# A change to a kernel

A Trainium2 kernel in raw Bass. Each change is traced through the code before it is run; then its result is given, and at the end why.

## The inputs

From the reference program:

~~~python
kernel_name = 'mk_audio_tower_d1_tok_audfeat512_r4_9cf363'
~~~

The reference program's inputs, by name, type and shape:

~~~text
x: float32 [64, 750, 2]
L0_tok_W: float32 [256, 128]
L0_tok_b: float32 [128]
L0_tok_gamma: float32 [128]
L0_tok_beta: float32 [128]
L0_attn_in_proj_w: float32 [384, 128]
L0_attn_in_proj_b: float32 [384]
L0_attn_out_proj_w: float32 [128, 128]
L0_attn_out_proj_b: float32 [128]
L0_attn_t: float32 [8]
L0_ffn_router_w: float32 [16, 128]
L0_ffn_gate_w: float32 [16, 128, 256]
L0_ffn_up_w: float32 [16, 128, 256]
L0_ffn_down_w: float32 [16, 256, 128]
~~~

## The kernel

This version passes the check below. Parts that the changes do not touch are left out, as marked.

~~~python
from contextlib import ExitStack
import numpy as np
import concourse.bass as bass
from concourse import mybir
F32 = mybir.dt.float32
U32 = mybir.dt.uint32
I32 = mybir.dt.int32
ALU = mybir.AluOpType
ACT = mybir.ActivationFunctionType
AX_X = mybir.AxisListType.X
P = 128
B = 64
S = 10
T = S // 2
D = 128
H = 8
DH = D // H
E = 16
F = 256
TOPK = 2
TOK = B * S
CHUNKS = S + 1
WROW = 2 * F + F
MAXB = TOK // P
NOV = (TOK * TOPK - E) // P
# ... lines 26 to 33 stand in the diff
FAR = -1e30
C_ID = 0
C_TRI = C_ID + P
C_ONE = C_TRI + P
C_HEAD = C_ONE + P
C_IOTA = C_HEAD + (2 * S - 1) * H
C_EBASE = C_IOTA + E
C_PAR = C_EBASE + TOPK * E
C_DIST = C_PAR + P
C_HALF = C_DIST + T * S
C_THR = C_HALF + T
C_BLK = C_THR + MAXB - 1
C_DST = C_BLK + NOV
C_TOK = C_DST + TOPK * T
C_WQKV = C_TOK + T
C_WOUT = C_WQKV + 3 * D
# ... lines 50 to 52 left out
C_END = C_BQKV + 3
def constants():
    p = np.arange(P)
    c = np.zeros((P, C_WQKV), np.float32)
    c[:, C_ID:C_ID + P] = np.eye(P)
    c[:, C_TRI:C_TRI + P] = p[:, None] < p[None, :]
# ... lines 59 to 65 stand in the diff
    c[:, C_HALF:C_HALF + T] = -0.5
    c[:, C_THR:C_THR + MAXB - 1] = P * np.arange(1, MAXB)
    c[:, C_BLK:C_BLK + NOV] = np.arange(NOV)
# ... lines 69 to 72 left out
def audio_tower(nc, first, rows_d, gb, t_head, table, toks, expert_w, out):
    with ExitStack() as ctx:
        def sb(name, shape, dt=F32):
            return ctx.enter_context(nc.sbuf_tensor(name, shape, dt))
        def sem(name):
            return ctx.enter_context(nc.semaphore(name))
        ps = ctx.enter_context(nc.psum_tensor("ps", [P, 8, 512], F32))
# ... lines 80 to 87 left out
        cst = sb("cst", [P, C_END])
        expW = sb("expW", [P, E * WROW])
# ... lines 90 to 99 left out
        hb = sb("hb", [P, T, D])
# ... lines 101 to 111 left out
        prod = sb("prod", [P, T, S * P])
        sT = sb("sT", [S * H, T, P])
        mx = sb("mx", [P, 2, H])
        den = sb("den", [P, 2, H])
        rden = sb("rden", [P, 2, H])
# ... lines 117 to 123 stand in the diff
        oh = sb("oh", [P, T, TOPK, E])
        count0 = sb("count0", [1, E])
        chosen = sb("chosen", [1, E])
# ... lines 127 to 129 left out
        spick = sb("spick", [P, T, TOPK, TOPK, E])
        slot = sb("slot", [P, T, TOPK], U32)
        ovm = sb("ovm", [1, E, MAXB - 1])
        nov = sb("nov", [1, E])
        novi = sb("novi", [1, E])
        eom = sb("eom", [1, NOV, E])
        eov = sb("eov", [1, NOV, E])
        eof = sb("eof", [1, NOV])
        eof2 = sb("eof2", [1, NOV])
        eob = sb("eob", [1, NOV])
        eor = sb("eor", [1, NOV])
# ... lines 141 to 161 stand in the diff
        in_ln = sem("in_ln")
        in_head = sem("in_head")
        in_table = sem("in_table")
        in_expert = sem("in_expert")
# ... lines 166 to 168 left out
        s_blank = sem("s_blank")
# ... lines 170 to 195 left out
        oT_ready = sem("oT_ready")
        a_ps = sem("a_ps")
# ... lines 198 to 204 stand in the diff
        wrc_ps = sem("wrc_ps")
        wrc_ready = sem("wrc_ready")
# ... lines 207 to 214 left out
        cnt_ps = sem("cnt_ps")
# ... lines 216 to 235 stand in the diff
        yt_ready = sem("yt_ready")
        comb_ps = sem("comb_ps")
        yb_in = [sem(f"yb_in{n}") for n in range(2)]
        fin_ready = sem("fin_ready")
        s_out = sem("s_out")
        ident = cst[:, C_ID:C_ID + P]
        outW = cst[:, C_WOUT:C_WOUT + D]
        routeW = cst[:, C_WROUTE:C_WROUTE + E]
        KEYS, VALUES, QUERIES = 0, 2, 6
# ... lines 245 to 256 stand in the diff
                query.rearrange("p (r b) -> p r b", r=2).unsqueeze(1).broadcast_to([P, b - a, 2, B]),
                kT[:, a * B:b * B].rearrange("p (k b) -> p k b", k=b - a).unsqueeze(2)
                .broadcast_to([P, b - a, 2, B]), ALU.mult)
# ... lines 260 to 271 left out
        def stream_ps(t):
# ... lines 273 to 281 stand in the diff
            sp.dma_start(xw[:, :], first).then_inc(in_first, 16)
            sp.dma_start(headT[:, :], t_head.partition_broadcast(2)).then_inc(in_head, 16)
            sp.wait_ge(s_blank, 2)
            sp.wait_ge(in_table, 16)
# ... lines 286 to 313 stand in the diff
            with sp.If(n_over > 1):
                with sp.Fori(1, NOV) as i:
# ... lines 316 to 331 stand in the diff
                nc.gpsimd.tensor_tensor(rstd[:, a:b], mve[:, a:b], cst[:, C_HALF + a:C_HALF + b],
# ... lines 333 to 337 left out
            nc.gpsimd.tensor_tensor(hb[:, :, :], h[:, :, :], gbo[:, 2, :].unsqueeze(1).broadcast_to([P, T, D]),
                                    ALU.add).then_inc(hb_ready, 1)
# ... lines 340 to 344 left out
            for t in range(T):
                pool.wait_ge(x2_ready, t + 1)
                nc.gpsimd.tensor_copy(pay[:, 1, t, 0:D], pay[:, 0, t, 0:D]).then_inc(twin_ready, 1)
                pool.wait_ge(w_ready, t + 1)
                pool.wait_ge(slot_ready, t + 1)
                for j in range(TOPK):
# ... lines 351 to 372 stand in the diff
            act.dma_start(tokB[0:1, :], rows_d).then_inc(in_rows, 16)
            act.dma_start(gbo[:, :, :].rearrange("p a d -> p (a d)"), gb.partition_broadcast(P)).then_inc(in_ln, 16)
            act.dma_start(cst[:, :], table).then_inc(in_table, 16)
# ... lines 376 to 381 left out
            nc.scalar.copy(wrc[:, :], ps[:, IDLE, 2 * P:2 * P + E]).then_inc(wrc_ready, 1)
            act.wait_ge(wor_ps, 1)
            nc.scalar.copy(wor[:, :], ps[:, IDLE, 3 * P:3 * P + E]).then_inc(wor_ready, 1)
            for t in range(0, T, 2):
                act.wait_ge(xnT_ps, t + 1)
                nc.scalar.copy(*twice(t)).then_inc(xnT_even, 1)
            act.wait_ge(qk_ps, 1)
            nc.scalar.activation(kT[:, :], ps[:, KEYS:KEYS + 2, :].rearrange("p a b -> p (a b)")[:, 0:TOK],
                                 ACT.Identity, bias=cst[:, C_BQKV + 1:C_BQKV + 2]).then_inc(k_ready, 1)
# ... lines 391 to 401 left out
            def take_heads(i):
                act.wait_ge(o_ps, i + 1)
                nc.scalar.activation(oT[:, i, :], ps[:, HEADS[i % 2], 0:P], ACT.Identity,
                                     bias=cst[:, C_BQKV + 2:C_BQKV + 3]).then_inc(oT_ready, 1)
            def take_residual():
                act.wait_ge(hbT_ps, 1)
                nc.scalar.copy(hbT[:, 0:4, :].rearrange("p t b -> p (t b)"), ps[:, HEADS[0], :])
                nc.scalar.copy(hbT[:, 4, :], ps[:, HEADS[1], 2 * P:3 * P]).then_inc(hbT_ready, 1)
            def normalised(t):
# ... lines 411 to 421 left out
                nc.scalar.activation(pay[:, 0, t, 0:D], stream_ps(t), ACT.Identity,
# ... lines 423 to 429 stand in the diff
                nc.scalar.activation(pay[:, 1, t, D + 1:D + 2], ed[:, t:t + 1], ACT.Copy,
                                     scale=pay[:, 0, t, D + 1:D + 2]).then_inc(w_ready, 1)
# ... lines 432 to 449 left out
            normalised(3)
# ... lines 451 to 491 stand in the diff
            def mark(ins):
                count[0] += 1
                ins.then_inc(dv, 1)
                return count[0]
            def need(step):
                dve.wait_ge(dv, step)
            nc.vector.memset(tokB[:, :], 0.0).then_inc(tokB_clear, 1)
# ... lines 499 to 505 stand in the diff
                    dve.wait_ge(proj_ps, t + 1)
                    got = mark(nc.vector.bn_stats(stats[:, t, :], ps[:, t, 0:D]))
# ... lines 508 to 514 left out
                nc.vector.tensor_scalar(mve[:, a:b], mv[:, a:b, 1], EPS_TOK, None, ALU.add).then_inc(var_ready, 1)
# ... lines 516 to 554 left out
            need(mark(nc.vector.tensor_tensor(
                bias[:, :, :].rearrange("r t (k h) -> r (t k) h", h=H),
# ... lines 557 to 563 stand in the diff
            def multiply(i, a, b):
                products(nc.vector, i, ps[:, QUERIES, i * P:(i + 1) * P], a, b).then_inc(prod_first, 1)
            def minus_max(i):
# ... lines 567 to 570 left out
                nc.vector.tensor_tensor(s, s, mx[:, b, :].unsqueeze(1).broadcast_to([P, S, H]),
                                        ALU.subtract).then_inc(sub_ready, 1)
# ... lines 573 to 589 left out
            def route(i):
# ... lines 591 to 595 left out
                nc.vector.tensor_tensor(
                    oh[:, i, :, :], cst[:, C_IOTA:C_IOTA + E].unsqueeze(1).broadcast_to([P, TOPK, E]),
                    topi[:, i, 0:TOPK].unsqueeze(2).broadcast_to([P, TOPK, E]), ALU.is_equal).then_inc(oh_ready, 1)
                nc.vector.tensor_tensor(gap[:, i:i + 1], top[:, i, 1:2], top[:, i, 0:1], ALU.subtract)
            def slots(t):
# ... lines 601 to 603 left out
                need(mark(nc.vector.tensor_tensor(
                    spick[:, t, :, :, :], oh[:, t, :, :].unsqueeze(2).broadcast_to([P, TOPK, TOPK, E]),
                    rank.unsqueeze(1).broadcast_to([P, TOPK, TOPK, E]), ALU.mult)))
# ... lines 607 to 612 stand in the diff
            minus_max(0)
# ... lines 614 to 625 left out
            weigh(3)
# ... lines 627 to 731 stand in the diff
            def keep_clock(n, bank=IDLE):
                for _ in range(n):
                    mm(ps[:, bank, 0:P], zeros[:, :], zeros[:, :], start=True, stop=True)
# ... lines 735 to 739 left out
            for t in range(T):
                mm(ps[:, t, 0:D], ones[:, :], tokB[:, 0:D], start=True, stop=False)
                for c in range(2):
                    a = (2 * t + c) * B
                    last = mm(ps[:, t, 0:D], xT[:, a:a + P], tokW[:, c, :], start=False, stop=(c == 1))
                last.then_inc(proj_ps, 1)
# ... lines 746 to 771 left out
            for k in range(S):
                last = values(k)
            last.then_inc(v_ps, 1)
            def scores(i, first=0, end=S):
# ... lines 776 to 786 left out
                for k in range(first, end):
# ... lines 788 to 790 left out
                    last = mm(o, cst[:, w:w + S * H], prod[:, i, k * P:(k + 1) * P], start=False, stop=(k == S - 1))
                if end == S:
                    last.then_inc(sT_ps, 1)
            def scores_T(i):
                pe.wait_ge(sT_ready, i + 1)
                nc.tensor.transpose(ps[:, SCORES[i], 0:S * H], sT[:, i, :],
                                    cst[0:S * H, C_ID:C_ID + S * H]).then_inc(scores_ps, 1)
            def residual_T():
                pe.wait_ge(q_ready, 1)
                pe.wait_ge(hb_ready, 1)
# ... lines 801 to 812 stand in the diff
                last.then_inc(o_ps, 1)
            def logits(i):
                mm(logits_ps(i), hbT[:, i, :], wrc[:, :], start=True, stop=False)
                pe.wait_ge(oT_ready, i + 1)
                mm(logits_ps(i), oT[:, i, :], wor[:, :], start=False, stop=True).then_inc(lg_ps, 1)
            def project(i):
                mm(stream_ps(i), ident, hb[:, i, :], start=True, stop=False)
                mm(stream_ps(i), oT[:, i, :], outW, start=False, stop=True).then_inc(a_ps, 1)
            def ranks(i):
                if i >= 1:
                    pe.wait_ge(slot_ready, i)
# ... lines 824 to 858 left out
            sum_keys(3)
# ... lines 860 to 947 stand in the diff
           L0_attn_out_proj_w, L0_attn_out_proj_b, L0_attn_t, L0_ffn_router_w, L0_ffn_gate_w,
# ... lines 949 to 961 left out
    data = {
        "first": _np.concatenate([x_t, tok_w], axis=1),
        "rows": _np.concatenate([_np.asarray(L0_tok_b), inb[:D]]).reshape(1, 2 * D),
        "gb": _np.concatenate([_np.asarray(v) for v in (L0_tok_gamma, L0_tok_beta, L0_attn_out_proj_b)]),
        "t_head": _np.asarray(L0_attn_t),
# ... lines 967 to 973 stand in the diff
    arrays, args = {}, []
    for name in _ARGS:
        v = a(data[name])
        arrays[name + "_dram"] = v
        args.append(nc.dram_tensor(name + "_dram", v.shape, _mybir.dt.from_np(v.dtype), kind="ExternalInput").ap())
# ... lines 979 to 982 left out
~~~

## The check

Each version is built for the chip and then run in the instruction-level simulator with its race detector on. The run must end, and the outputs must be finite and agree with the reference within bounds. A version can fail by a data race, a semaphore race, a deadlock, NaN or inf, wrong values, a read of memory that it has not written, or a refusal by the build. The simulator fills memory that was never written with NaN and refuses most reads of bytes that still belong to an earlier tile. The race detector takes semaphore waits and drains, with what follows from them, as order. Queue order serves between TensorE's matmuls and transposes, except in the row-tile case below; on another engine it does not order a compute instruction's write after an earlier compute instruction's read, whatever the distance. It also counts as data races, when nothing orders them, two engines on one PSUM bank and 32-partition quadrant, reads included; two matmuls from different row tiles of one tiling mode into one bank and quadrant; and two Pool instructions in which different Q7 cores both read or both write the same 16 partitions, the cores being counted from each operand's start partition. A wait on an engine's compute instruction covers its earlier compute instructions. Most reads of SBUF or PSUM bytes last written under another tensor's name are refused, padding included.

## Change 1, to the kernel above

~~~diff
--- before.py
+++ after.py
@@ -26,8 +26,9 @@
 BLK = E + 1
 ROWS = E * TOK
 ROW = D + 3
-TAIL = 4
-NBUF = 4
+TAIL = 5
+SENT = BLK - TAIL
+NEAR = 4
 FILL = 10
 EPS_TOK = 1e-3
 EPS_LN = 1e-5
@@ -59,7 +60,7 @@
     c[:, C_ONE:C_ONE + P] = 1.0
     c[:, C_HEAD + (S - 1) * H:C_HEAD + S * H] = (p[:, None] // DH == np.arange(H)[None, :]) * DH ** -0.5
     c[:, C_IOTA:C_IOTA + E] = np.arange(E)
-    c[0, C_EBASE:C_EBASE + E] = np.arange(E) * TOK
+    c[0, C_EBASE:C_EBASE + E] = np.arange(E) * TOK + 1
     c[0:2, C_PAR:C_PAR + P] = np.arange(2)[:, None] == p[None, :] // B
     q = 2 * np.arange(T)[None, :, None] + np.arange(2)[:, None, None]
     c[0:2, C_DIST:C_DIST + T * S] = (-(q - np.arange(S)[None, None, :]) ** 2.0).reshape(2, T * S)
@@ -117,7 +118,6 @@
         v = sb("v", [P, S * D])
         prodv = sb("prodv", [P, 3, S * D])
         oT = sb("oT", [P, T, P])
-        h2 = sb("h2", [P, T, D])
         pay = sb("pay", [P, TOPK, T, ROW])
         top = sb("top", [P, T, 8])
         topi = sb("topi", [P, T, 8], U32)
@@ -141,21 +141,22 @@
         eor2 = sb("eor2", [1, NOV])
         ctl = sb("ctl", [1, 1 + 2 * NOV], I32)
         blank = sb("blank", [P, FILL, ROW])
-        xs = sb("xs", [P, NBUF, ROW])
-        meta = sb("meta", [P, BLK + NOV, 3])
-        xsT = sb("xsT", [P, NBUF, P])
-        sg = sb("sg", [P, NBUF, F])
-        hid = sb("hid", [P, 2, F])
-        hidT = sb("hidT", [P, 2, 2, P])
-        ys = sb("ys", [P, NBUF, D])
-        yi = sb("yi", [P, NBUF], U32)
+        pose = sb("pose", [P, T, NEAR])
+        near = prod[:, 0:2, :].rearrange("p t c -> p (t c)").rearrange("p (t c) -> p t c", t=T)
+        xs = sb("xs", [P, BLK, ROW])
+        xsT = sb("xsT", [P, NEAR, P])
+        sg = sb("sg", [P, 3, F])
+        hidT = sb("hidT", [P, 3, F])
+        expO = sb("expO", [P, WROW])
+        ys = sb("ys", [P, SENT, D])
         yb = sb("yb", [P, T, TOPK, D])
-        iota = sb("iota", [P, TOK])
-        comb = sb("comb", [P, TAIL, TOK])
+        iota = sb("iota", [P, TOK + NEAR * P])
+        comb = prod[:, 2:T, :].rearrange("p t c -> p (t c)")[:, 0:TAIL * TOK].rearrange("p (n c) -> p n c", n=TAIL)
         yt = sb("yt", [P, TAIL, D])
         acc = sb("acc", [P, T, D])
         fin = sb("fin", [P, T, D])
-        disp = nc.dram_tensor("disp", [ROWS, ROW], F32).ap()
+        sent = nc.dram_tensor("sent", [ROWS + P, ROW], F32).ap()
+        disp = sent[1:1 + ROWS, :]
         ybuf = nc.dram_tensor("ybuf", [TOPK * TOK, D], F32).ap()
         in_first = sem("in_first")
         in_rows = sem("in_rows")
@@ -198,7 +199,6 @@
         al = sem("al")
         stats_ready = sem("stats_ready")
         x2_ready = sem("x2_ready")
-        h2_ready = sem("h2_ready")
         hbT_ps = sem("hbT_ps")
         hbT_ready = sem("hbT_ready")
         rs_ready = sem("rs_ready")
@@ -216,20 +216,22 @@
         slot_ready = sem("slot_ready")
         ctl_ready = sem("ctl_ready")
         s_disp = sem("s_disp")
-        xs_in = [sem(f"xs_in{u}") for u in range(NBUF)]
+        pose_ready = sem("pose_ready")
+        near_ready = sem("near_ready")
+        xg_ps = sem("xg_ps")
+        xg_ready = sem("xg_ready")
+        meta_in = sem("meta_in")
+        xs_in = [sem(f"xs_in{e}") for e in range(NEAR, BLK)]
+        over_in = sem("over_in")
         xs_over = sem("xs_over")
-        xs_used = sem("xs_used")
         xsT_ps = sem("xsT_ps")
         xsT_ready = sem("xsT_ready")
         g_ps = sem("g_ps")
         sg_ready = sem("sg_ready")
         hid_ready = sem("hid_ready")
-        hidT_ps = sem("hidT_ps")
-        hidT_ready = sem("hidT_ready")
         y_ps = sem("y_ps")
         y_ready = sem("y_ready")
-        y_taken = sem("y_taken")
-        y_out = [sem(f"y_out{u}") for u in range(NBUF)]
+        y_out = sem("y_out")
         in_toks = sem("in_toks")
         y_clear = sem("y_clear")
         comb_ready = sem("comb_ready")
@@ -245,12 +247,11 @@
         SCORES = (5, 0, 4, 3, 6)
         HEADS, ROUTE = (1, 7), 2
         IDLE = 5
-        FREED = 6
         ON_DVE = 3
-        GATE, ROWS_T, HID_T, RESULT = (0, 1, 3, 4), 5, 6, (7, 2)
-        FIRST_ROWS = (5, 6, 7)
+        NEAR_ROWS = 5
+        COMBINED = (0, 4)
+        GATE, ROWS_T, RESULT = (3, 6, 7), 2, (1, 5)
         HALVES = ((0, 3), (3, T))
-        SENT_Y = BLK - TAIL
         def products(engine, i, query, a=0, b=S):
             return engine.tensor_tensor(
                 prod[:, i, a * P:b * P].rearrange("p (k r b) -> p k r b", k=b - a, r=2),
@@ -273,9 +274,21 @@
             return ps[:, HEADS[t % 2], P:P + D]
         def ranks_ps():
             return ps[:, ROUTE, 0:TOPK * E]
-        OVER_ROWS = 3
         def combined(t):
-            return ps[:, (1, 5)[t // 4], (t % 4) * D:(t % 4 + 1) * D]
+            n = int(t >= HALVES[1][0])
+            c = (t - HALVES[n][0]) * D
+            return ps[:, COMBINED[n], c:c + D]
+        def base_matmuls(t):
+            nc.tensor.matmul(combined(t), ident, hb[:, t, :], start=t in (HALVES[0][0], HALVES[1][0]), stop=False,
+                             skip_group_check=True)
+            nc.tensor.matmul(combined(t), oT[:, t, :], outW, start=False, stop=True, skip_group_check=True)
+        def near_rows(a, b):
+            return ps[:, COMBINED[0], 3 * D:3 * D + P] if a == 0 else ps[:, NEAR_ROWS, a * P:b * P]
+        def landed(engine, e):
+            if e < NEAR:
+                engine.wait_ge(meta_in, 16)
+            else:
+                engine.wait_ge(xs_in[e - NEAR], 16)
         block = ctx.enter_context(nc.Block())
         @block.sync
         def _(sp):
@@ -286,28 +299,28 @@
             sp.dma_start(disp.rearrange("(p n r) c -> p n (r c)", p=P, r=FILL),
                          blank[:, :, :].rearrange("p r c -> p (r c)").unsqueeze(1)
                          .broadcast_to([P, ROWS // P // FILL, FILL * ROW])).then_inc(s_filled, 16)
-            for g in range(0, E, NBUF):
-                sp.dma_start(expW[:, g * WROW:(g + NBUF) * WROW],
-                             expert_w[:, g * WROW:(g + NBUF) * WROW]).then_inc(in_expert, 16)
+            for g in range(0, E, 4):
+                sp.dma_start(expW[:, g * WROW:(g + 4) * WROW],
+                             expert_w[:, g * WROW:(g + 4) * WROW]).then_inc(in_expert, 16)
             sp.dma_start(iota[:, :], toks.partition_broadcast(P)).then_inc(in_toks, 16)
             sp.wait_ge(zeros_set, 1)
             sp.dma_start(ybuf.rearrange("(p n) c -> p n c", p=P),
                          zeros[:, :].unsqueeze(1).broadcast_to([P, TOPK * T, D])).then_inc(y_clear, 16)
             sp.wait_ge(s_disp, 16 * T * TOPK)
-            for u in range(NBUF):
-                sp.dma_start(xs[:, u, :], disp[u * TOK:u * TOK + P, :]).then_inc(xs_in[u], 16)
-            with sp.Fori(1, E // NBUF) as g:
-                for u in range(NBUF):
-                    row = sp.snap((g * NBUF + u) * TOK)
-                    sp.wait_ge(xs_used, g * NBUF + (u - NBUF + 1))
-                    sp.dma_start(xs[:, u, :], disp[bass.ds(row, P), :]).then_inc(xs_in[u], 16)
+            def rows_in(e):
+                sp.dma_start(xs[:, e, :], disp[e * TOK:e * TOK + P, :]).then_inc(xs_in[e - NEAR], 16)
+            rows_in(NEAR)
+            sp.dma_start(xs[:, 0:NEAR, D:ROW], disp.rearrange("(e r) c -> r e c", e=E)[0:P, 0:NEAR, D:ROW]
+                         ).then_inc(meta_in, 16)
+            for e in range(NEAR + 1, E):
+                rows_in(e)
             sp.wait_ge(ctl_ready, 1)
             n_over = sp.value_load(ctl[0:1, 0:1], min_val=0, max_val=NOV)
+            weights = sp.value_load(ctl[0:1, 1:2], min_val=0, max_val=E - 1) * WROW
             row = sp.value_load(ctl[0:1, 1 + NOV:2 + NOV], min_val=0, max_val=ROWS // P - 1) * P
-            sp.wait_ge(xs_used, E - NBUF + 1)
-            sp.dma_start(xs[:, 0, :], disp[bass.ds(row, P), :]).then_inc(xs_in[0], 16)
-            for u in range(NBUF):
-                sp.wait_ge(y_out[u], 16 * (SENT_Y // NBUF + (u < SENT_Y % NBUF)))
+            sp.dma_start(xs[:, E, :], disp[bass.ds(row, P), :]).then_inc(xs_in[E - NEAR], 16)
+            sp.dma_start(expO[:, :], expert_w[:, bass.ds(weights, WROW)]).then_inc(over_in, 16)
+            sp.wait_ge(y_out, 16 * SENT)
             yv = ybuf.rearrange("(p t j) c -> p t j c", p=P, j=TOPK)
             for n, (a, b) in enumerate(HALVES):
                 sp.dma_start(yb[:, a:b, :, :], yv[:, a:b, :, :]).then_inc(yb_in[n], 16)
@@ -316,16 +329,21 @@
                     with sp.If(i < n_over):
                         row = sp.snap(sp.value_load(ctl[0:1, bass.ds(i + (1 + NOV), 1)],
                                                     min_val=0, max_val=ROWS // P - 1) * P)
-                        sp.wait_ge(comb_ps, i + (TAIL - 1))
+                        weights = sp.snap(sp.value_load(ctl[0:1, bass.ds(i + 1, 1)],
+                                                        min_val=0, max_val=E - 1) * WROW)
+                        sp.wait_ge(comb_ps, 2 * i + 2 * (TAIL - 1))
                         sp.dma_start(xs[:, 0, :], disp[bass.ds(row, P), :]).then_inc(xs_over, 16)
-            sp.wait_ge(fin_ready, 1)
-            sp.dma_start(out.rearrange("b (t r) d -> r b t d", r=2)[0], fin[0:B, :, :]).then_inc(s_out, 16)
-            sp.wait_ge(s_out, 16 * 2)
+                        sp.dma_start(expO[:, :], expert_w[:, bass.ds(weights, WROW)]).then_inc(xs_over, 16)
+            for n, (a, b) in enumerate(HALVES):
+                sp.wait_ge(fin_ready, n + 1)
+                sp.dma_start(out.rearrange("b (t r) d -> r b t d", r=2)[0, :, a:b, :], fin[0:B, a:b, :]
+                             ).then_inc(s_out, 16)
+            sp.wait_ge(s_out, 16 * 4)
         @block.gpsimd
         def _(pool):
             nc.gpsimd.memset(blank[:, :, :], 0.0).then_inc(s_blank, 1)
             pool.wait_ge(s_blank, 1)
-            nc.gpsimd.memset(blank[:, :, D:ROW], float(4 * TOPK * TOK)).then_inc(s_blank, 1)
+            nc.gpsimd.memset(blank[:, :, D:ROW].bitcast(U32), 4 * TOPK * TOK).then_inc(s_blank, 1)
             pool.wait_ge(in_table, 16)
             def power(n, a, b):
                 pool.wait_ge(var_ready, n)
@@ -351,22 +369,15 @@
                     if j == 1:
                         pool.wait_ge(twin_ready, t + 1)
                     nc.gpsimd.indirect_dma_start(
-                        out=disp, out_offset=bass.IndirectOffsetOnAxis(ap=slot[:, t, j:j + 1], axis=0),
+                        out=sent, out_offset=bass.IndirectOffsetOnAxis(ap=slot[:, t, j:j + 1], axis=0),
                         in_=pay[:, j, t, :], in_offset=None).then_inc(s_disp, 16)
-            def scatter(u, done):
+            pool.wait_ge(y_clear, 16)
+            for e in range(SENT):
+                pool.wait_ge(y_ready, e + 1)
                 nc.gpsimd.indirect_dma_start(
-                    out=ybuf, out_offset=bass.IndirectOffsetOnAxis(ap=yi[:, u:u + 1], axis=0),
-                    in_=ys[:, u, :], in_offset=None, bounds_check=TOPK * TOK - 1,
-                    oob_is_err=False).then_inc(done, 16)
-            pool.wait_ge(y_clear, 16)
-            with pool.Fori(0, SENT_Y // NBUF) as g:
-                for u in range(NBUF):
-                    pool.wait_ge(y_ready, g * NBUF + (u + 1))
-                    pool.sem_inc(y_taken, 1)
-                    scatter(u, y_out[u])
-            for e in range(SENT_Y // NBUF * NBUF, SENT_Y):
-                pool.wait_ge(y_ready, e + 1)
-                scatter(e % NBUF, y_out[e % NBUF])
+                    out=ybuf, out_offset=bass.IndirectOffsetOnAxis(ap=xs[:, e, D:D + 1].bitcast(U32), axis=0),
+                    in_=ys[:, e, :], in_offset=None, bounds_check=TOPK * TOK - 1,
+                    oob_is_err=False).then_inc(y_out, 16)
         @block.scalar
         def _(act):
             act.wait_ge(tokB_clear, 1)
@@ -423,7 +434,6 @@
                                      bias=nmr[:, t:t + 1], scale=rstd[:, t:t + 1]).then_inc(x2_ready, 1)
                 act.wait_ge(al, 6 * t + 4)
                 nc.scalar.activation(ed1[:, t:t + 1], ed[:, t:t + 1], ACT.Ln, bias=ones[:, 0:1]).then_inc(al, 1)
-                nc.scalar.copy(h2[:, t, :], stream_ps(t)).then_inc(h2_ready, 1)
                 act.wait_ge(al, 6 * t + 5)
                 nc.scalar.activation(pay[:, 0, t, D + 1:D + 2], ed1[:, t:t + 1], ACT.Exp, scale=-1.0).then_inc(al, 1)
                 act.wait_ge(al, 6 * t + 6)
@@ -451,41 +461,36 @@
             take_heads(4)
             normalised(4)
             nc.scalar.activation(actw[:, :], ones[0:1, 0:1], ACT.Silu)
-            def take_rows(b, src, e, bank=ROWS_T):
-                act.wait_ge(xsT_ps, e + 1)
-                nc.scalar.copy(xsT[:, b, :], ps[:, bank, 0:P]).then_inc(xsT_ready, 1)
-                nc.scalar.copy(meta[:, bass.ds(e, 1), :].rearrange("p a c -> p (a c)"),
-                               xs[:, src, D:ROW]).then_inc(xs_used, 1)
+            def take_rows(e):
+                act.wait_ge(xsT_ps, e - NEAR + 1)
+                nc.scalar.copy(xsT[:, e % NEAR, :], ps[:, ROWS_T, 0:P]).then_inc(xsT_ready, 1)
             def silu(b, e):
                 act.wait_ge(g_ps, e + 1)
                 nc.scalar.activation(sg[:, b, :], ps[:, GATE[b], 0:F], ACT.Silu).then_inc(sg_ready, 1)
             def take_result(b, n, e):
                 act.wait_ge(y_ps, e + 1)
                 nc.scalar.copy(yt[:, n, :], ps[:, RESULT[b], 0:D]).then_inc(yt_ready, 1)
-            AHEAD = 3
-            for e in range(AHEAD):
-                take_rows(e, e, e, FIRST_ROWS[e])
-            with act.Fori(0, E // NBUF - 1) as g:
-                for u in range(NBUF):
-                    silu(u, g * NBUF + u)
-                    take_rows((u + AHEAD) % NBUF, (u + AHEAD) % NBUF, g * NBUF + (u + AHEAD))
-            for e in range(E - NBUF, BLK):
-                silu(e % NBUF, e)
-                if e + AHEAD < BLK:
-                    take_rows((e + AHEAD) % NBUF, (e + AHEAD) % NBUF, e + AHEAD)
-                if e - 2 >= SENT_Y:
-                    take_result(e % 2, e - 2 - SENT_Y, e - 2)
-            for e in range(BLK - 2, BLK):
-                take_result(e % 2, e - SENT_Y, e)
+            for e in range(2):
+                silu(e, e)
+            for e in range(BLK):
+                if e + 2 < BLK:
+                    silu((e + 2) % 3, e + 2)
+                if e >= SENT:
+                    take_result(e % 2, e - SENT, e)
+                if e + NEAR < BLK:
+                    take_rows(e + NEAR)
             n_over = act.value_load(ctl[0:1, 0:1], min_val=0, max_val=NOV)
             with act.If(n_over > 1):
                 with act.Fori(1, NOV) as i:
                     with act.If(i < n_over):
-                        take_rows(0, 0, i + E, OVER_ROWS)
+                        act.wait_ge(xsT_ps, i + (BLK - NEAR))
+                        nc.scalar.copy(xsT[:, 0, :], ps[:, ROWS_T, 0:P]).then_inc(xsT_ready, 1)
                         silu(0, i + E)
                         take_result(0, 0, i + E)
-            act.wait_ge(fin_ready, 1)
-            act.dma_start(out.rearrange("b (t r) d -> r b t d", r=2)[1], fin[B:P, :, :]).then_inc(s_out, 16)
+            for n, (a, b) in enumerate(HALVES):
+                act.wait_ge(fin_ready, n + 1)
+                act.dma_start(out.rearrange("b (t r) d -> r b t d", r=2)[1, :, a:b, :], fin[B:P, a:b, :]
+                              ).then_inc(s_out, 16)
         @block.vector
         def _(dve):
             count = [0]
@@ -499,7 +504,7 @@
             nc.vector.memset(zeros[:, :], 0.0).then_inc(zeros_set, 1)
             nc.vector.memset(eps[:, :], EPS_LN)
             nc.vector.memset(ones[:, :], 1.0).then_inc(ones_set, 1)
-            nc.vector.memset(ctl[:, :], 0).then_inc(hid_ready, 1)
+            nc.vector.memset(ctl[:, :], 0)
             dve.wait_ge(in_ln, 16)
             def centre(n, a, b):
                 for t in range(a, b):
@@ -557,7 +562,7 @@
                 cst[0:2, C_DIST:C_DIST + T * S].unsqueeze(2).broadcast_to([2, T * S, H]),
                 sig[:, 3, :].unsqueeze(1).broadcast_to([2, T * S, H]), ALU.mult)))
             nc.vector.tensor_scalar(bias[:, :, :], bias[:, :, :], FAR, None, ALU.max).then_inc(bias_ready, 1)
-            nc.vector.tensor_copy(pay[:, :, :, D], cst[:, C_DST:C_TOK].rearrange("p (j t) -> p j t", j=TOPK))
+            nc.vector.tensor_copy(pay[:, :, :, D].bitcast(U32), cst[:, C_DST:C_TOK].rearrange("p (j t) -> p j t", j=TOPK))
             nc.vector.tensor_copy(pay[:, :, :, D + 2], cst[:, C_TOK:C_WQKV].unsqueeze(1).broadcast_to([P, TOPK, T]))
             dve.wait_ge(qk_ps, 2)
             dve.wait_ge(k_ready, 1)
@@ -607,6 +612,16 @@
                 with nc.allow_low_precision(reason="row numbers: whole, below 2**24, so exact in fp32 and uint32"):
                     nc.vector.tensor_reduce(slot[:, t, :], spick[:, t, :, :, :].rearrange("p j i e -> p j (i e)"),
                                             AX_X, ALU.add).then_inc(slot_ready, 1)
+            def place(t):
+                nc.vector.tensor_reduce(pose[:, t, :], spick[:, t, :, :, 0:NEAR].rearrange("p j i e -> p e (j i)"),
+                                        AX_X, ALU.add).then_inc(pose_ready, 1)
+            def near_slots(t, a=0, b=NEAR):
+                dve.wait_ge(in_toks, 16)
+                dve.wait_ge(pose_ready, t + 1)
+                nc.vector.tensor_tensor(
+                    near[:, t, a * P:b * P].rearrange("p (e s) -> p e s", s=P),
+                    iota[:, TOK + a * P:TOK + b * P].rearrange("p (e s) -> p e s", s=P),
+                    pose[:, t, a:b].unsqueeze(2).broadcast_to([P, b - a, P]), ALU.is_equal).then_inc(near_ready, 1)
             for i in range(ON_DVE):
                 multiply(i, 0, S // 2)
                 multiply(i, S // 2, S)
@@ -627,105 +642,109 @@
             route(1)
             stream_stats(1)
             slots(0)
+            place(0)
+            near_slots(0)
             minus_max(4)
             softmax(4)
             weigh(4)
             route(2)
             stream_stats(2)
             slots(1)
+            place(1)
+            near_slots(1)
             route(3)
             stream_stats(3)
             slots(2)
+            place(2)
+            near_slots(2)
             slots(3)
+            place(3)
+            near_slots(3)
             route(4)
             stream_stats(4)
             slots(4)
-            dve.wait_ge(cnt_ps, 1)
-            cnt = ps[0:1, ROUTE, P:P + TOPK * E]
-            need(mark(nc.vector.tensor_copy(count0[:, :], cnt[:, 0:E])))
-            need(mark(nc.vector.tensor_tensor(chosen[:, :], count0[:, :], cnt[:, E:TOPK * E], ALU.add)))
-            need(mark(nc.vector.tensor_tensor(ovm[:, :, :], chosen[:, :].unsqueeze(2).broadcast_to([1, E, MAXB - 1]),
-                                              cst[0:1, C_THR:C_BLK].unsqueeze(1).broadcast_to([1, E, MAXB - 1]),
-                                              ALU.is_gt)))
-            need(mark(nc.vector.tensor_reduce(nov[:, :], ovm[:, :, :], AX_X, ALU.add)))
-            need(mark(nc.vector.tensor_tensor_scan(novi[:, :], cst[0:1, C_ONE:C_ONE + E], nov[:, :], 0.0,
-                                                   ALU.mult, ALU.add)))
-            mark(nc.vector.tensor_copy(ctl[0:1, 0:1], novi[0:1, E - 1:E]))
-            need(mark(nc.vector.tensor_tensor(
-                eom[:, :, :], novi[0:1, :].unsqueeze(1).broadcast_to([1, NOV, E]),
-                cst[0:1, C_BLK:C_BLK + NOV].unsqueeze(2).broadcast_to([1, NOV, E]), ALU.is_le)))
-            mark(nc.vector.tensor_tensor(eov[:, :, :], eom[:, :, :], nov[0:1, :].unsqueeze(1)
-                                         .broadcast_to([1, NOV, E]), ALU.mult))
-            need(mark(nc.vector.tensor_reduce(eof[:, :], eom[:, :, :], AX_X, ALU.add)))
-            mark(nc.vector.tensor_reduce(eob[:, :], eov[:, :, :], AX_X, ALU.add))
-            need(mark(nc.vector.tensor_scalar(eof2[:, :], eof[:, :], float(E - 1), None, ALU.min)))
-            mark(nc.vector.tensor_copy(ctl[0:1, 1:1 + NOV], eof2[:, :]))
-            need(mark(nc.vector.scalar_tensor_tensor(eor[:, :], eof2[:, :], float(MAXB), cst[0:1, C_BLK:C_BLK + NOV],
-                                                     ALU.mult, ALU.add)))
-            need(mark(nc.vector.tensor_tensor(eor2[:, :], eor[:, :], eob[:, :], ALU.subtract)))
-            need(mark(nc.vector.tensor_scalar(eor[:, :], eor2[:, :], 1.0, float(ROWS // P - 1), ALU.add, ALU.min)))
-            need(mark(nc.vector.tensor_copy(ctl[0:1, 1 + NOV:], eor[:, :])))
-            nc.vector.sem_inc(ctl_ready, 1)
+            place(4)
+            near_slots(4, 0, 1)
+            near_slots(4, 1, NEAR)
+            dve.wait_ge(xg_ps, 1)
+            nc.vector.tensor_copy(xsT[:, 0, :], near_rows(0, 1)).then_inc(xg_ready, 1)
+            dve.wait_ge(xg_ps, 2)
+            nc.vector.tensor_copy(xsT[:, 1:NEAR, :].rearrange("p e s -> p (e s)"),
+                                  near_rows(1, NEAR)).then_inc(xg_ready, 1)
+            def count_over():
+                dve.wait_ge(cnt_ps, 1)
+                cnt = ps[0:1, ROUTE, P:P + TOPK * E]
+                need(mark(nc.vector.tensor_copy(count0[:, :], cnt[:, 0:E])))
+                need(mark(nc.vector.tensor_tensor(chosen[:, :], count0[:, :], cnt[:, E:TOPK * E], ALU.add)))
+                need(mark(nc.vector.tensor_tensor(ovm[:, :, :], chosen[:, :].unsqueeze(2).broadcast_to([1, E, MAXB - 1]),
+                                                  cst[0:1, C_THR:C_BLK].unsqueeze(1).broadcast_to([1, E, MAXB - 1]),
+                                                  ALU.is_gt)))
+                need(mark(nc.vector.tensor_reduce(nov[:, :], ovm[:, :, :], AX_X, ALU.add)))
+                need(mark(nc.vector.tensor_tensor_scan(novi[:, :], cst[0:1, C_ONE:C_ONE + E], nov[:, :], 0.0,
+                                                       ALU.mult, ALU.add)))
+            def owners():
+                mark(nc.vector.tensor_copy(ctl[0:1, 0:1], novi[0:1, E - 1:E]))
+                need(mark(nc.vector.tensor_tensor(
+                    eom[:, :, :], novi[0:1, :].unsqueeze(1).broadcast_to([1, NOV, E]),
+                    cst[0:1, C_BLK:C_BLK + NOV].unsqueeze(2).broadcast_to([1, NOV, E]), ALU.is_le)))
+                mark(nc.vector.tensor_tensor(eov[:, :, :], eom[:, :, :], nov[0:1, :].unsqueeze(1)
+                                             .broadcast_to([1, NOV, E]), ALU.mult))
+                need(mark(nc.vector.tensor_reduce(eof[:, :], eom[:, :, :], AX_X, ALU.add)))
+            def over_rows():
+                mark(nc.vector.tensor_reduce(eob[:, :], eov[:, :, :], AX_X, ALU.add))
+                need(mark(nc.vector.tensor_scalar(eof2[:, :], eof[:, :], float(E - 1), None, ALU.min)))
+                mark(nc.vector.tensor_copy(ctl[0:1, 1:1 + NOV], eof2[:, :]))
+                need(mark(nc.vector.scalar_tensor_tensor(eor[:, :], eof2[:, :], float(MAXB), cst[0:1, C_BLK:C_BLK + NOV],
+                                                         ALU.mult, ALU.add)))
+                need(mark(nc.vector.tensor_tensor(eor2[:, :], eor[:, :], eob[:, :], ALU.subtract)))
+                need(mark(nc.vector.tensor_scalar(eor[:, :], eor2[:, :], 1.0, float(ROWS // P - 1), ALU.add, ALU.min)))
+                need(mark(nc.vector.tensor_copy(ctl[0:1, 1 + NOV:], eor[:, :])))
+                nc.vector.sem_inc(ctl_ready, 1)
             def gated(b, e):
                 dve.wait_ge(sg_ready, e + 1)
-                nc.vector.tensor_tensor(hid[:, b % 2, :], sg[:, b, :], ps[:, GATE[b], F:2 * F],
+                nc.vector.tensor_tensor(hidT[:, b, :], sg[:, b, :], ps[:, GATE[b], F:2 * F],
                                         ALU.mult).then_inc(hid_ready, 1)
-            def take_hidden(b, e):
-                dve.wait_ge(hidT_ps, e + 1)
-                nc.vector.tensor_copy(hidT[:, b, :, :].rearrange("p c s -> p (c s)"),
-                                      ps[:, HID_T, 0:F]).then_inc(hidT_ready, 1)
-            def result(b, u, e):
+            def result(e):
+                landed(dve, e)
                 dve.wait_ge(y_ps, e + 1)
-                nc.vector.tensor_copy(yi[:, u:u + 1], meta[:, bass.ds(e, 1), 0:1].rearrange("p a c -> p (a c)"))
-                nc.vector.tensor_scalar(ys[:, u, :], ps[:, RESULT[b], 0:D],
-                                        meta[:, bass.ds(e, 1), 1:2].rearrange("p a c -> p (a c)"), None,
+                nc.vector.tensor_scalar(ys[:, e, :], ps[:, RESULT[e % 2], 0:D], xs[:, e, D + 1:D + 2], None,
                                         ALU.mult).then_inc(y_ready, 1)
+            def spread(n, e):
+                nc.vector.tensor_scalar(comb[:, n, :], iota[:, 0:TOK], xs[:, e, D + 2:D + 3], xs[:, e, D + 1:D + 2],
+                                        ALU.is_equal, ALU.mult).then_inc(comb_ready, 1)
+            count_over()
             gated(0, 0)
-            for e in range(NBUF + 1):
-                gated((e + 1) % NBUF, e + 1)
-                take_hidden(e % 2, e)
-                if e >= 1:
-                    result((e - 1) % 2, (e - 1) % NBUF, e - 1)
-            def spread(n, e):
-                dve.wait_ge(xs_used, e + 1)
-                dve.wait_ge(in_toks, 16)
-                m = meta[:, bass.ds(e, 1), :].rearrange("p a c -> p (a c)")
-                nc.vector.tensor_scalar(comb[:, n, :], iota[:, :], m[:, 2:3], m[:, 1:2],
-                                        ALU.is_equal, ALU.mult).then_inc(comb_ready, 1)
-            def later(k, e):
-                if not (isinstance(e, int) and e + 1 >= BLK):
-                    gated((k + 2) % NBUF, e + 1)
-                take_hidden((k + 1) % 2, e)
-                if isinstance(e, int) and e - 1 >= SENT_Y:
-                    spread(e - 1 - SENT_Y, e - 1)
-                    return
-                dve.wait_ge(y_out[k], (e - (k + 1)) * (16 // NBUF))
-                result(k % 2, k, e - 1)
-            with dve.Fori(1, E // NBUF - 1) as g:
-                for k in range(NBUF):
-                    later(k, g * NBUF + (k + 1))
-            for k in range(NBUF):
-                later(k, E - NBUF + 1 + k)
-            spread(E - SENT_Y, E)
-            dve.wait_ge(h2_ready, T)
-            for n, (a, b) in enumerate(HALVES):
-                dve.wait_ge(yb_in[n], 16)
-                need(mark(nc.vector.tensor_tensor(acc[:, a:b, :], h2[:, a:b, :], yb[:, a:b, 0, :], ALU.add)))
-                summed = mark(nc.vector.tensor_tensor(acc[:, a:b, :], acc[:, a:b, :], yb[:, a:b, 1, :], ALU.add))
-            dve.wait_ge(comb_ps, TAIL)
+            owners()
+            gated(1, 1)
+            over_rows()
+            for e in range(BLK):
+                if e + 2 < BLK:
+                    gated((e + 2) % 3, e + 2)
+                if e < SENT:
+                    result(e)
+                if 0 <= e - 5 < TAIL:
+                    landed(dve, SENT + e - 5)
+                    spread(e - 5, SENT + e - 5)
             n_over = dve.value_load(ctl[0:1, 0:1], min_val=0, max_val=NOV)
             with dve.If(n_over > 1):
                 with dve.Fori(1, NOV) as i:
                     with dve.If(i < n_over):
                         gated(0, i + E)
-                        take_hidden(0, i + E)
-                        spread(0, i + E)
-                        dve.wait_ge(comb_ps, i + TAIL)
+                        dve.wait_ge(xs_over, i * 32)
+                        spread(0, 0)
+                        dve.wait_ge(comb_ps, 2 * i + 2 * TAIL)
                         nc.vector.tensor_copy(ctl[0:1, 1:2], ctl[0:1, 1:2])
-            need(summed)
-            nc.vector.tensor_tensor(fin[:, 0:4, :], acc[:, 0:4, :],
-                                    ps[:, 1, :].rearrange("p (t d) -> p t d", t=4), ALU.add)
-            nc.vector.tensor_tensor(fin[:, 4, :], acc[:, 4, :], combined(4), ALU.add).then_inc(fin_ready, 1)
+            added = []
+            for n, (a, b) in enumerate(HALVES):
+                dve.wait_ge(yb_in[n], 16)
+                added.append(mark(nc.vector.tensor_tensor(acc[:, a:b, :], yb[:, a:b, 0, :], yb[:, a:b, 1, :],
+                                                          ALU.add)))
+            for n, (a, b) in enumerate(HALVES):
+                dve.wait_ge(comb_ps, 2 * (TAIL - 1) + n + 1)
+                need(added[n])
+                nc.vector.tensor_tensor(fin[:, a:b, :], acc[:, a:b, :],
+                                        ps[:, COMBINED[n], 0:(b - a) * D].rearrange("p (t d) -> p t d", d=D),
+                                        ALU.add).then_inc(fin_ready, 1)
         @block.tensor
         def _(pe):
             mm = nc.tensor.matmul
@@ -801,12 +820,17 @@
                 for t in range(4):
                     nc.tensor.transpose(ps[:, HEADS[0], t * P:(t + 1) * P], hb[:, t, :], ident)
                 nc.tensor.transpose(ps[:, HEADS[1], 2 * P:3 * P], hb[:, 4, :], ident).then_inc(hbT_ps, 1)
+            def gather(t, a, b):
+                pe.wait_ge(x2_ready, t + 1)
+                pe.wait_ge(near_ready, t + 1 + int(t == T - 1 and a > 0))
+                return mm(near_rows(a, b), pay[:, 0, t, 0:D], near[:, t, a * P:b * P],
+                          start=(t == 0 and a > 0), stop=(t == T - 1), skip_group_check=True)
             def sum_keys(i):
                 pe.wait_ge(wv_ready, i + 1)
                 if i < 2:
                     pe.wait_ge(hbT_ready, 1)
                 else:
-                    pe.wait_ge(h2_ready, i - 1)
+                    pe.wait_ge(x2_ready, i - 1)
                 for k in range(S):
                     last = mm(ps[:, HEADS[i % 2], 0:P], prodv[:, i % 3, k * P:(k + 1) * P], ident,
                               is_transpose=True, start=(k == 0), stop=(k == S - 1))
@@ -860,88 +884,93 @@
             logits(3)
             project(3)
             ranks(2)
+            for t in range(*HALVES[0]):
+                base_matmuls(t)
+            gather(0, 0, 1)
+            gather(0, 1, NEAR)
             sum_keys(4)
             ranks(3)
             logits(4)
             project(4)
+            gather(1, 0, 1)
+            gather(1, 1, NEAR)
+            gather(2, 0, 1)
+            gather(2, 1, NEAR)
             ranks(4)
-            pe.wait_ge(slot_ready, T)
+            for t in range(*HALVES[1]):
+                base_matmuls(t)
+            gather(3, 0, 1)
+            gather(3, 1, NEAR)
+            gather(4, 0, 1).then_inc(xg_ps, 1)
+            gather(4, 1, NEAR).then_inc(xg_ps, 1)
             for t in range(T):
                 last = mm(ps[:, ROUTE, P:P + TOPK * E], cst[:, C_ONE:C_ONE + P],
                           oh[:, t, :, :].rearrange("p j e -> p (j e)"), start=(t == 0), stop=(t == T - 1))
             last.then_inc(cnt_ps, 1)
-            keep_clock(16, FREED)
-            pe.wait_ge(h2_ready, T)
-            pe.wait_ge(in_expert, 16 * (E // NBUF))
-            def rows_T(src, e, landed, count, bank=ROWS_T):
-                pe.wait_ge(landed, count)
-                nc.tensor.transpose(ps[:, bank, 0:P], xs[:, src, 0:D], ident).then_inc(xsT_ps, 1)
-            def gate_up(b, e, w):
-                pe.wait_ge(xsT_ready, e + 1)
-                mm(ps[:, GATE[b], :], xsT[:, b, :], expW[:, bass.ds(w * WROW, 2 * F)],
-                   start=True, stop=True).then_inc(g_ps, 1)
-            def hidden_T(b, e):
-                pe.wait_ge(hid_ready, e + 2)
+            pe.wait_ge(in_expert, 16 * 4)
+            def gate_up(b, r, w):
+                for c in range(4):
+                    last = mm(ps[:, GATE[b], c * P:(c + 1) * P], w[:, c * P:(c + 1) * P], xsT[:, r, :],
+                              start=True, stop=True)
+                last.then_inc(g_ps, 1)
+            def down(b, r, w, e):
+                pe.wait_ge(hid_ready, e + 1)
                 for c in range(2):
-                    last = nc.tensor.transpose(ps[:, HID_T, c * P:(c + 1) * P],
-                                               hid[:, b, c * P:(c + 1) * P], ident)
-                last.then_inc(hidT_ps, 1)
-            def down(b, e, w):
-                pe.wait_ge(hidT_ready, e + 1)
-                for c in range(2):
-                    last = mm(ps[:, RESULT[b], 0:D], hidT[:, b, c, :],
-                              expW[:, bass.ds(w * WROW + (2 * F + c * D), D)], start=(c == 0), stop=(c == 1))
+                    last = mm(ps[:, RESULT[r], 0:D], hidT[:, b, c * P:(c + 1) * P],
+                              w[:, 2 * F + c * D:2 * F + (c + 1) * D], start=(c == 0), stop=(c == 1))
                 last.then_inc(y_ps, 1)
-            def combine(n, made, first=False):
+            def weights(e):
+                return expW[:, e * WROW:(e + 1) * WROW] if e < E else expO[:, :]
+            def block_gate_up(e):
+                if e < NEAR:
+                    pe.wait_ge(xg_ready, min(e, 1) + 1)
+                else:
+                    pe.wait_ge(xsT_ready, e - NEAR + 1)
+                if e == E:
+                    pe.wait_ge(over_in, 16)
+                gate_up(e % 3, e % NEAR, weights(e))
+            def block_down(e):
+                if 2 <= e < SENT + 2:
+                    pe.wait_ge(y_ready, e - 1)
+                elif e >= 2:
+                    pe.wait_ge(yt_ready, e - 1 - SENT)
+                if e == 1:
+                    pe.wait_ge(xg_ready, 2)
+                down(e % 3, e % 2, weights(e), e)
+            def rows_T(e):
+                if e > NEAR:
+                    pe.wait_ge(xsT_ready, e - NEAR)
+                landed(pe, e)
+                nc.tensor.transpose(ps[:, ROWS_T, 0:P], xs[:, e, 0:D], ident).then_inc(xsT_ps, 1)
+            def combine(n, made):
                 pe.wait_ge(yt_ready, made)
                 pe.wait_ge(comb_ready, made)
                 for t in range(T):
-                    last = mm(combined(t), comb[:, n, t * P:(t + 1) * P], yt[:, n, :], start=first and t % 4 == 0,
+                    last = mm(combined(t), comb[:, n, t * P:(t + 1) * P], yt[:, n, :], start=False,
                               stop=True, skip_group_check=True)
-                last.then_inc(comb_ps, 1)
-            def step(r, e):
-                in_loop = not isinstance(e, int)
-                n = r + 3
-                if in_loop or e + 3 < BLK:
-                    pe.wait_ge(xsT_ready, e + 3)
-                    rows_T(n % NBUF, e + 3, xs_in[n % NBUF], (e - r) * (16 // NBUF) + 16 * (n // NBUF + 1))
-                if in_loop or e + 2 < BLK:
-                    if in_loop or e >= 1:
-                        pe.wait_ge(hid_ready, e)
-                    gate_up((r + 2) % NBUF, e + 2, e + 2 if in_loop or e + 2 < E else owner0)
-                if in_loop or e >= 1:
-                    pe.wait_ge(hidT_ready, e)
-                hidden_T(r % 2, e)
-                if in_loop or e >= 1:
-                    down((r + 1) % 2, e - 1, e - 1)
-            rows_T(0, 0, xs_in[0], 16, FIRST_ROWS[0])
-            rows_T(1, 1, xs_in[1], 16, FIRST_ROWS[1])
-            gate_up(0, 0, 0)
-            rows_T(2, 2, xs_in[2], 16, FIRST_ROWS[2])
-            gate_up(1, 1, 1)
-            step(0, 0)
-            with pe.Fori(0, E // NBUF - 1) as g:
-                for k in range(NBUF):
-                    step(k + 1, g * NBUF + (k + 1))
-            step((E - 3) % NBUF, E - 3)
+                    if t + 1 in (HALVES[0][1], HALVES[1][1]):
+                        last.then_inc(comb_ps, 1)
+            block_gate_up(0)
+            block_gate_up(1)
+            for e in range(BLK):
+                if e + 2 < BLK:
+                    block_gate_up(e + 2)
+                block_down(e)
+                if e + NEAR < BLK:
+                    rows_T(e + NEAR)
+                if e - 1 >= SENT:
+                    combine(e - 1 - SENT, e - SENT)
+            combine(TAIL - 1, TAIL)
             pe.wait_ge(ctl_ready, 1)
             n_over = pe.value_load(ctl[0:1, 0:1], min_val=0, max_val=NOV)
-            owner0 = pe.value_load(ctl[0:1, 1:2], min_val=0, max_val=E - 1)
-            for e in range(E - 2, BLK):
-                step(e % NBUF, e)
-                if e - 2 >= SENT_Y:
-                    combine(e - 2 - SENT_Y, e - 1 - SENT_Y, e - 2 == SENT_Y)
-            down(0, E, owner0)
-            for n in range(TAIL - 2, TAIL):
-                combine(n, n + 1)
             with pe.If(n_over > 1):
                 with pe.Fori(1, NOV) as i:
                     with pe.If(i < n_over):
-                        owner = pe.value_load(ctl[0:1, bass.ds(i + 1, 1)], min_val=0, max_val=E - 1)
-                        rows_T(0, i + E, xs_over, i * 16, OVER_ROWS)
-                        gate_up(0, i + E, owner)
-                        hidden_T(0, i + E)
-                        down(0, i + E, owner)
+                        pe.wait_ge(xs_over, i * 32)
+                        nc.tensor.transpose(ps[:, ROWS_T, 0:P], xs[:, 0, 0:D], ident).then_inc(xsT_ps, 1)
+                        pe.wait_ge(xsT_ready, i + (BLK - NEAR))
+                        gate_up(0, 0, expO)
+                        down(0, 0, expO, i + E)
                         combine(0, i + TAIL)
 _ARGS = ["first", "rows", "gb", "t_head", "table", "toks", "expert_w"]
 def kernel(x, L0_tok_W, L0_tok_b, L0_tok_gamma, L0_tok_beta, L0_attn_in_proj_w, L0_attn_in_proj_b,
@@ -967,7 +996,8 @@
         "table": _np.concatenate([constants(), _np.asarray(L0_attn_in_proj_w).T, _np.asarray(L0_attn_out_proj_w).T,
                                   _np.asarray(L0_ffn_router_w).T, _np.asarray(L0_attn_out_proj_w),
                                   inb.reshape(3, D).T], axis=1),
-        "toks": _np.arange(TOK, dtype=_np.float32),
+        "toks": _np.concatenate([_np.arange(TOK), (_np.arange(NEAR)[:, None] * TOK + _np.arange(P)[None, :] + 1).ravel()]
+                                ).astype(_np.float32),
         "expert_w": _np.concatenate(ex, axis=2).reshape(P, E * WROW),
     }
     nc = _bacc.Bacc("TRN2", target_bir_lowering=False, num_devices=1)
~~~

### Trace

1. Hunks in order.
- Constants: TAIL 5, SENT = 17-5 = 12, NEAR 4; C_EBASE rows gain +1.
- SBUF: h2, meta, hid and yi go. pose, expO, a 17-slot xs and a 12-slot ys come. near and comb become views of prod. disp is `sent[1:1 + ROWS, :]`.
- Semaphores: h2_ready, xs_used, hidT_* and y_taken go. pose_ready, near_ready, xg_*, meta_in, 13 xs_in and over_in come; y_out is single.
- Banks: COMBINED (0,4), near rows in bank 0 cols 384..511 and bank 5 cols 128..511, GATE (3,6,7), ROWS_T 2, RESULT (1,5).
- SP loads blocks 4..15, metadata of 0..3, and the overflow block with expO. Pool scatters 12 blocks.
- ACT, DVE and PE loops are unrolled; the output goes out in halves; toks grows to 1152 values.

2. Row numbers. A slot is now 1 + 640e + position, at most 10240; sent has 10368 rows. `disp` starts at row 1, so disp row 640e + position is kept. The second EBASE half stays 0, and `spick` is summed over (i e), so the +1 enters once. pose is the slot if the token chose e, else 0. toks holds 640e+s+1, never 0, so an unchosen token matches nothing. Position 128 of e=0 gives 129, against 1..128 in its section: no match. Unwritten row 0 and the tail rows of sent lie outside every load.

3. Metadata bits. `blank[..., D:ROW].bitcast(U32)` holds 5120 and `pay[..., D].bitcast(U32)` holds converted integers. Could the blank's tiny float in D+1 or D+2 hurt? 5120 as fp32 bits is about 7e-42. Even if it compared equal to token 0, the weight is about 7e-42, and the blank row's x is zero. The scatter skips 5120 > 1279. Finite and harmless.

4. Aliasing of prod. near covers 2·1280 = 2560 = 5·512 columns, and comb uses 3200 of 3840. They are disjoint, under one tensor name. near_slots(0) comes when minus_max has already consumed the scores of blocks 0 and 1, and PE's transposes follow its reads of prod. comb is first written after weigh(4), hence after scores(4). The waits inside minus_max are left out; its PSUM reads depend on those transposes.

5. Gather. `near_rows` gets lhsT pay [tokens, D] and rhs near [tokens, slots], so the output is [D, slots], the xsT form. Bank 0: base_matmuls(0) has start=True, then t=1,2 and the near columns with start False find clear bits and overwrite. gather(0,1,NEAR) starts bank 5. Would a later start clear either? Between them the printed calls touch sum_keys (1/7), ranks (2), project (1/7) and base 3 (bank 4). logits_ps and the body of ranks are left out, so their banks rest unseen. The old keep_clock(16, FREED) is gone; no printed keep_clock falls there.
near_ready reaches 5 at near_slots(4,0,1) and 6 at the next; the gathers wait 5 and 6. pay comes with x2_ready.

6. Deadlock around the gathers. gather(0) precedes sum_keys(4) and needs near_slots(0), which DVE issues before minus_max(4), relying only on route(1), stats(1), ranks(0). ranks(3) waits slot_ready 3, from slots(2), which needs ranks(2), already issued. gather(2) needs near 3, before slots(3). ranks(4) waits slot_ready 4, issued before route(4). near_slots needs in_toks, and SP issues that DMA before `sp.wait_ge(zeros_set, 1)`. No cycle.

7. Removed waits. `slot_ready, T` before the counts: near_ready 5 comes after slots(4) on DVE, so bank 2 has been read. h2_ready in sum_keys: x2_ready marks ACT's last printed read of stream_ps, with the copy gone; DVE's route and stats of that block come before it. hid_ready lost its memset increment and `down` now waits e+1.

8. First blocks. DVE copies bank 0 after xg_ps 1, while PE goes on to banks 5, 2 and 3. It copies bank 5 after xg_ps 2, and down(1), which writes bank 5, waits xg_ready 2. rows_T(4) writes bank 2 after down(0) waited hid_ready 1, and gated(0) follows DVE's reads of cnt. gate_up(2) in bank 7 follows x2_ready 5 on PE. Bank 1 is free for down(0) likewise.

9. Steady trip e=6. gate_up(8) writes bank 7, last read by gated(5); down(5) waited hid_ready 6. It needs xsT_ready 5, take_rows(8). hidT slot 2 is rewritten by gated(8), which follows g_ps 9, behind down(5). down(6) waits y_ready 5, result(4). rows_T(10) waits xsT_ready 6, take_rows(9), so bank 2 has been read. take_rows(10) writes slot 2 after gate_up(6). The sg slot is protected the same way.

10. Turn to the tail. down(13) waits y_ready 12; down(14) waits yt_ready 1 (block 12); down(16) waits 3 (block 14). combine(0,1) runs at e=13, combine(4,5) at the end. DVE spreads at e=5..9 for blocks 12..16; block 16 needs xs_in[12], loaded after ctl_ready, which over_rows has already raised. gate_up(16) waits over_in. The combines keep start=False on base bits of banks 0 and 4.

11. Layout of experts. `w[:, c*P:(c+1)*P]` as stationary gives [f, slots] in four quarters: gate 0..255, up 256..511. hidT chunk c is then the stationary for down with rows f of chunk c, as the old transposes gave. Each of the four quarters is one matmul in one bank, so cleared bits cost nothing.

12. Scatter and end. Pool's index xs[:, e, D] is ordered by y_ready, since result waited `landed`. SP waits y_out 192 = 12·16. comb_ps rises twice per combine, so 9 frees bank 0 and 10 bank 4; PE at bank 4 does not meet DVE at bank 0. s_out totals 4·16.

13. Overflow i=1. SP waits comb_ps 10 after y_out; both DMAs give xs_over 32. xsT_ps and xsT_ready 14, hid_ready and y_ps 18, yt_ready and comb_ready 6, comb_ps 12: every count agrees. ACT's load of ctl follows y_ps 17, behind over_in, behind ctl_ready. n_over 0 loads row 76·128 of blanks.

14. Space: the growth is about 361 words per partition, small; semaphores rise by seven. DVE operands take at most one PSUM input each.

15. Weighing. No fault was found in the printed lines. The riskiest new access is the gather accumulating in bank 0 beside the base sums; it is closed by `start=(t == 0 and a > 0)` together with base_matmuls' first start. Unseen banks of logits_ps and the left-out body of ranks are the remaining doubt. The forecast is a pass.

Verdict before the run: it passes the check (chance of passing: 85 in 100).

### Result

The version passed the check. It also gave the right result on a Trainium2 chip.

## Why change 1 passed

A near version failed with a data race:

~~~text
PsumBankConflict: PSUM bank conflict (core 0): DVE READ(ps) and the earlier PE WRITE(ps) both use PSUM bank 5, partitions 0-31, and nothing orders them: the earlier instruction is PE instruction #237 and engine DVE is only synchronized with PE instructions through #236.
Prior Instruction I-1309 :  PE Matmult wait:S[near_ready]>=6 out=[dt.float32@ps_set+2688:[[4096, 128], [1, 384]]] in=[dt.float32@prod_set+2176:[[6400, 128], [1, 384]], dt.float32@pay_set+524:[[1310, 128], [1, 128]]] start_tensor_calc=False stop_tensor_calc=True tile_size=(128, 128) tile_position=(0, 0)  update:S[xg_ps]++1
[cut]
~~~

From that version to this one:

~~~diff
--- before.py
+++ after.py
@@ -283,4 +283,6 @@
                              skip_group_check=True)
             nc.tensor.matmul(combined(t), oT[:, t, :], outW, start=False, stop=True, skip_group_check=True)
+        def near_rows(a, b):
+            return ps[:, COMBINED[0], 3 * D:3 * D + P] if a == 0 else ps[:, NEAR_ROWS, a * P:b * P]
         def landed(engine, e):
             if e < NEAR:
@@ -666,8 +668,8 @@
             near_slots(4, 1, NEAR)
             dve.wait_ge(xg_ps, 1)
-            nc.vector.tensor_copy(xsT[:, 0, :], ps[:, NEAR_ROWS, 0:P]).then_inc(xg_ready, 1)
+            nc.vector.tensor_copy(xsT[:, 0, :], near_rows(0, 1)).then_inc(xg_ready, 1)
             dve.wait_ge(xg_ps, 2)
             nc.vector.tensor_copy(xsT[:, 1:NEAR, :].rearrange("p e s -> p (e s)"),
-                                  ps[:, NEAR_ROWS, P:NEAR * P]).then_inc(xg_ready, 1)
+                                  near_rows(1, NEAR)).then_inc(xg_ready, 1)
             def count_over():
                 dve.wait_ge(cnt_ps, 1)
@@ -819,9 +821,9 @@
                     nc.tensor.transpose(ps[:, HEADS[0], t * P:(t + 1) * P], hb[:, t, :], ident)
                 nc.tensor.transpose(ps[:, HEADS[1], 2 * P:3 * P], hb[:, 4, :], ident).then_inc(hbT_ps, 1)
-            def gather(t, a=0, b=NEAR):
+            def gather(t, a, b):
                 pe.wait_ge(x2_ready, t + 1)
                 pe.wait_ge(near_ready, t + 1 + int(t == T - 1 and a > 0))
-                return mm(ps[:, NEAR_ROWS, a * P:b * P], pay[:, 0, t, 0:D], near[:, t, a * P:b * P],
-                          start=(t == 0), stop=(t == T - 1), skip_group_check=True)
+                return mm(near_rows(a, b), pay[:, 0, t, 0:D], near[:, t, a * P:b * P],
+                          start=(t == 0 and a > 0), stop=(t == T - 1), skip_group_check=True)
             def sum_keys(i):
                 pe.wait_ge(wv_ready, i + 1)
@@ -885,15 +887,19 @@
             for t in range(*HALVES[0]):
                 base_matmuls(t)
-            gather(0)
+            gather(0, 0, 1)
+            gather(0, 1, NEAR)
             sum_keys(4)
             ranks(3)
             logits(4)
             project(4)
-            gather(1)
-            gather(2)
+            gather(1, 0, 1)
+            gather(1, 1, NEAR)
+            gather(2, 0, 1)
+            gather(2, 1, NEAR)
             ranks(4)
             for t in range(*HALVES[1]):
                 base_matmuls(t)
-            gather(3)
+            gather(3, 0, 1)
+            gather(3, 1, NEAR)
             gather(4, 0, 1).then_inc(xg_ps, 1)
             gather(4, 1, NEAR).then_inc(xg_ps, 1)
~~~

The easiest place to break is the hand-over of the gathered rows. DVE copies block 0's rows after `dve.wait_ge(xg_ps, 1)` while PE goes straight on to `gather(4, 1, NEAR)`, which writes bank 5.

In the near version both parts lay in `NEAR_ROWS`, so DVE read columns 0 to 127 of bank 5 while the next matmul wrote columns 128 to 511. The message shows this: output offset 2688 = 5·512 + 128, 384 columns, and DVE synchronized only through #236 while the writer is #237. The columns are disjoint, but the PSUM page's rule goes by bank and 32-partition quadrant, and the message applies it.

Here `near_rows` puts block 0 at `ps[:, COMBINED[0], 3 * D:3 * D + P]`, bank 0, columns 384 to 511. The first copy reads bank 0 while PE writes bank 5; the second waits for `xg_ps` 2.

Sharing bank 0 with the base sums holds because `base_matmuls(0)` starts the bank and `start=(t == 0 and a > 0)` is False for block 0, so its first gather overwrites clear bits and clears nothing. PE's next write to bank 0 after the gathers is `combine`, and it follows `block_gate_up(0)` on PE, which waits for `xg_ready` 1, the increment of the first copy. The pass, in the simulator and on the chip, agrees.

The trace in hindsight. The forecast was right. Step 8 decided it, with step 5 for the start flags: DVE reads bank 0 while PE goes on to banks 5 and 2. Step 8 is false in adding bank 3: `block_gate_up(0)`, which writes it, waits for `xg_ready` 1 and so comes after that copy. The slip does not touch the verdict.

Step 9 holds at "last read by gated(5); down(5) waited hid_ready 6": down(5) comes before gate_up(8) as said, and bank 7 is indeed GATE[2]. Recounted also: 2560 + 3200 within 5·1280 = 6400, `y_out` 192, `comb_ps` 10 and 12, `xs_over` 32.

Steps 4 and 5 rested on left-out lines, the waits of `minus_max` and the banks of `logits_ps` and `ranks`; the pass settles these for the simulated order.

To carry over. When an accumulation is split so that another engine can read one part early, check that every TensorE write not ordered after that read goes to another bank or 32-partition quadrant, and that the part moved into a shared bank does not issue a start that clears the neighbour's bits.
